# A change to a kernel

A Trainium2 kernel in Tile for eight cores. Each change is traced through the code before it is run; then its result is given, and at the end why.

## The inputs

From the reference program:

~~~python
kernel_name = 'mk_sandwich_d1_jaxref_r8_1efdc5'
~~~

The reference program's inputs, by name, type and shape, before any split over the cores:

~~~text
L0_attn_in_sequence_bwc: bfloat16 [2, 2048, 128]
L0_attn_projection_1nck: bfloat16 [1, 16, 128, 8]
L0_attn_halves: bfloat16 [16, 28]
L0_attn_diagonals_nk: bfloat16 [16, 8]
L0_attn_mixer_w: bfloat16 [128, 128]
L0_attn_mixer_b: bfloat16 [128]
L0_ffn_gate_w: bfloat16 [8, 128]
L0_ffn_beta: bfloat16 [8]
L0_ffn_gate_proj_w: bfloat16 [8, 128, 256]
L0_ffn_up_proj_w: bfloat16 [8, 128, 256]
L0_ffn_down_proj_w: bfloat16 [8, 256, 128]
L0_ffn_shared_gate_w: bfloat16 [1, 128, 256]
L0_ffn_shared_up_w: bfloat16 [1, 128, 256]
L0_ffn_shared_down_w: bfloat16 [1, 256, 128]
~~~

## The kernel

This version passes the check below.

~~~python
from contextlib import ExitStack
import ml_dtypes
import numpy as np
import concourse.bass as bass
from concourse import mybir
from concourse.libnrt import PhysicalAddress, get_dma_mask_from_physical
from concourse.replica_groups import logical_to_physical_core_id
A = mybir.AluOpType
F = mybir.ActivationFunctionType
X = mybir.AxisListType.X
bf = mybir.dt.bfloat16
f32 = mybir.dt.float32
E = mybir.EngineType
EPS = 1e-5
LAG = 16
KSEL = 2
CHUNKS = ((0,), (1,), (2,), (3,))
NC = len(CHUNKS)
TIE = 1e-6
def input_shard_spec():
    return {"L0_attn_in_sequence_bwc": ("core_a", ("core_b", "hbm"), None)}
def _consts():
    mask = np.kron(np.eye(16), np.ones((8, 8))).astype(np.float32)
    sym = np.zeros((8, 8, 36), np.float32)
    iu, ju = np.triu_indices(8, 1)
    for n, (i, j) in enumerate(zip(iu, ju)):
        sym[i, j, n] = 1
        sym[j, i, n] = 1
    for d in range(8):
        sym[d, d, 28 + d] = 1
    sym = np.tile(sym.reshape(8, 288), (16, 1))
    tie = np.tile(-TIE / 2 * np.arange(8, dtype=np.float32), (128, 1))
    s3 = np.zeros((128, 2), np.float32)
    s3[:, 1] = 1
    s3[1] = (1, -1)
    return np.concatenate([mask, sym, tie, s3], 1).astype(ml_dtypes.bfloat16)
def kernel(tc, ins, outs):
    nc = tc.nc
    x = ins["L0_attn_in_sequence_bwc"]
    out = outs[0]
    c1_d = nc.inline_tensor(_consts(), name="c1")
    V, S, P, T = nc.vector, nc.scalar, nc.gpsimd, nc.tensor
    mm = T.matmul
    with ExitStack() as es:
        sb = es.enter_context(tc.sbuf_pool(name="sb", bufs=1))
        wk = es.enter_context(tc.sbuf_pool(name="wk", bufs=2))
        fw = {
            n: es.enter_context(tc.sbuf_pool(name="f" + n, bufs=b)) for n, b in (("sg", 19), ("hh", 7), ("xet", 8))
        }
        psg = es.enter_context(tc.psum_pool(name="psg", bufs=2))
        psu = es.enter_context(tc.psum_pool(name="psu", bufs=2))
        psm = es.enter_context(tc.psum_pool(name="psm", bufs=2))
        psa = es.enter_context(tc.psum_pool(name="psa", bufs=1))
        es.enter_context(tc.manual_schedule(engines={E.PE, E.DVE, E.Activation, E.SP, E.Pool}))
        def pst(tag, shape, dt=f32):
            pool = {"pg": psg, "pu": psu, "pm": psm, "aa": psa, "ab": psa}[tag]
            return pool.tile(shape, dt, name=tag)
        def sbt(shape, dt, name):
            return sb.tile(shape, dt, name=name)
        def bc(ap, n):
            return ap.rearrange("p (t o) -> p t o", o=1).to_broadcast([128, ap.shape[1], n])
        qn = sbt([16, 128, 8], bf, "qn")
        nc.sync.dma_start(out=qn[:], in_=ins["L0_attn_projection_1nck"][0])
        xs = sbt([128, 4, 128], bf, "xs")
        nc.sync.dma_start(out=xs[:, 0:2], in_=x[0, 0:256].rearrange("(p t) c -> p t c", t=2))
        for t in (2, 3):
            nc.sync.dma_start(
                out=xs[:, t], in_=x[0, 128 * t : 128 * t + 128].rearrange("(a i) c -> i a c", i=2)
            )
        c1t = sbt([128, 426], bf, "c1t")
        nc.sync.dma_start(out=c1t[:], in_=c1_d[:, :])
        msk, sym, tie, s3 = c1t[:, 0:128], c1t[:, 128:416], c1t[:, 416:424], c1t[0:3, 424:426]
        hd = sbt([128, 36], bf, "hd")
        hv = ins["L0_attn_halves"][:, :].rearrange("n (o i) -> n o i", o=1).to_broadcast([16, 8, 28])
        dv = ins["L0_attn_diagonals_nk"][:, :].rearrange("n (o i) -> n o i", o=1).to_broadcast([16, 8, 8])
        nc.sync.dma_start(out=hd[:, 0:28], in_=hv)
        nc.sync.dma_start(out=hd[:, 28:36], in_=dv)
        gwt = sbt([128, 8], bf, "gwt")
        nc.sync.dma_start(out=gwt[:], in_=ins["L0_ffn_gate_w"][:, :].rearrange("e c -> c e"))
        wm = sbt([128, 128], bf, "wm")
        nc.sync.dma_start(out=wm[:], in_=ins["L0_attn_mixer_w"][:, :])
        bcol = sbt([128, 1], bf, "bcol")
        nc.sync.dma_start(out=bcol[:], in_=ins["L0_attn_mixer_b"][:].rearrange("(c o) -> c o", o=1))
        betat = sbt([128, 8], bf, "betat")
        nc.sync.dma_start(out=betat[:], in_=ins["L0_ffn_beta"][:].partition_broadcast(128))
        wg = sbt([128, 9, 256], bf, "wg")
        wu = sbt([128, 9, 256], bf, "wu")
        wd = sbt([128, 9, 2, 128], bf, "wd")
        nc.sync.dma_start(out=wg[:, 8], in_=ins["L0_ffn_shared_gate_w"][0])
        nc.sync.dma_start(out=wu[:, 8], in_=ins["L0_ffn_shared_up_w"][0])
        nc.sync.dma_start(out=wd[:, 8], in_=ins["L0_ffn_shared_down_w"][0].rearrange("(p j) h -> p j h", j=2))
        def load_experts(w, name, h):
            e = slice(h * 4, h * 4 + 4)
            pat = "e (p j) h -> p e j h" if w is wd else "e h m -> h e m"
            kw = {"j": 2} if w is wd else {}
            return nc.sync.dma_start(out=w[:, e], in_=ins[f"L0_ffn_{name}_proj_w"][e].rearrange(pat, **kw))
        warm = sbt([128, 128], bf, "warm")
        V.memset(warm[:], 0.5)
        idf = sbt([128, 128], f32, "idf")
        V.memset(idf[:], 0.0)
        P.affine_select(
            out=idf[:], in_=idf[:], compare_op=A.not_equal, fill=1.0, base=0,
            pattern=[[-1, 128]], channel_multiplier=1,
        )
        dum = sbt([128, 2], f32, "dum")
        V.memset(dum[:], 1.0)
        epst = sbt([128, 1], f32, "epst")
        V.memset(epst[:], EPS)
        nhalf = sbt([128, 4], f32, "nhalf")
        V.memset(nhalf[:], -0.5)
        S.activation(dum[:, 0:1], dum[:, 1:2], F.Sqrt)
        pid = nc.vector.partition_id()
        base = (pid // 4) * 4
        idt = sbt([128, 128], bf, "idt")
        V.tensor_copy(idt[:], idf[:])
        idb = idt[:]
        jg = sbt([128, 144], bf, "jg")
        V.tensor_scalar(jg[:, 0:128], idf[:], -1.0 / 128, None, A.add)
        jc = jg[:, 0:128]
        def keep_warm(tile, n):
            for _ in range(n):
                mm(tile, warm[:], warm[:], start=True, stop=True)
        dt0 = pst("ab", [128, 128])
        keep_warm(dt0[:], 16)
        cw = sbt([128, 4, 128], bf, "cw")
        P.memset(cw[:], 0.0)
        sall = sbt([128, 8, 8], f32, "sall")
        och = [sbt([128, len(ts), 128], bf, f"och{c}") for c, ts in enumerate(CHUNKS)]
        every = [sbt([(128, 64, 64)[i], 8, 2, 128], bf, f"ev{i}") for i in range(3)]
        cc = es.enter_context(
            tc.collective(
                replica_groups=[list(range(8))], shared_outs=[sall[:]] + [ev[:] for ev in every], sems=1 + NC
            )
        )
        xt = sbt([128, 4, 128], bf, "xt")
        q = sbt([128, 16, 8], bf, "q")
        pqn = pst("pu", [128, 8, 16], bf)
        for k in range(8):
            T.transpose(pqn[:, k], qn[:, :, k], idt[0:16, 0:16])
        keep_warm(dt0[:], 1)
        px = pst("pm", [128, 2, 128], bf)
        for i in range(2):
            T.transpose(px[:, i], xs[:, i], idb)
        S.copy(q[:], pqn[:].rearrange("c k n -> c n k"))
        S.copy(xt[:, 0:2], px[:])
        st = sbt([128, 4, 6], f32, "st")
        mv = sbt([128, 4, 2], f32, "mv")
        for t in range(2):
            V.bn_stats(st[:, t], xs[:, t])
        keep_warm(dt0[:], 2)
        qf = q[:].rearrange("c n k -> c (n k)")
        pq = pst("pu", [128, 128])
        mm(pq[:], jc, qf, start=True, stop=True)
        qhl = sbt([128, 2, 128], bf, "qhl")
        S.copy(qhl[:, 0], pq[:])
        px = [pst(tag, [128, 128], bf) for tag in ("pm", "aa")]
        T.transpose(px[0][:], xs[:, 2], idb)
        pqt = pst("pu", [128, 128])
        mm(pqt[:], qf, jc, start=True, stop=True)
        keep_warm(dt0[:], 1)
        S.copy(xt[:, 2], px[0][:])
        T.transpose(px[1][:], xs[:, 3], idb)
        S.copy(xt[:, 3], px[1][:])
        m1, v1 = mv[:, :, 0], mv[:, :, 1]
        v1e = sbt([128, 4], f32, "v1e")
        rr1 = sbt([128, 4], f32, "rr1")
        def spread_of(ts):
            V.tensor_scalar(v1e[:, ts], v1[:, ts], EPS, None, A.add)
            V.reciprocal(rr1[:, ts], v1e[:, ts])
        for t in range(2):
            V.bn_aggr(mv[:, t], st[:, t])
        V.bn_stats(st[:, 2], xs[:, 2])
        spread_of(slice(0, 2))
        V.bn_stats(st[:, 3], xs[:, 3])
        V.tensor_tensor(qhl[:, 1], pq[:], qhl[:, 0], A.subtract)
        for t in range(2, 4):
            V.bn_aggr(mv[:, t], st[:, t])
        spread_of(slice(2, 4))
        r1 = sbt([128, 4], f32, "r1")
        sd1 = sbt([128, 4], f32, "sd1")
        for ts in (slice(0, 2), slice(2, 4)):
            S.activation(r1[:, ts], rr1[:, ts], F.Sqrt)
        mp = sbt([128, 8, 36], bf, "mp")
        P.tensor_tensor(
            mp[:],
            sym.rearrange("p (j i) -> p j i", j=8),
            hd[:].rearrange("p (o i) -> p o i", o=1).to_broadcast([128, 8, 36]),
            A.mult,
        )
        pz = [pst("pg", [128, 2, 128]), pst("pg", [128, 1, 128]), pst("aa", [128, 1, 128])]
        zs = sbt([128, 4, 128], bf, "zs")
        for p, ts in zip((pz[:1], pz[1:]), ((0, 1), (2, 3))):
            for k in range(2):
                for t in ts:
                    mm(
                        p[(t - ts[0]) % len(p)][:, t if t < 2 else 0], xt[:, t], qhl[:, k],
                        start=(k == 0 and t != 1), stop=(k == 1 and t != 0),
                    )
        V.tensor_tensor(zs[:, 0:2], pz[0][:], bc(r1[:, 0:2], 128), A.mult)
        S.activation(zs[:, 2], pz[1][:, 0], F.Copy, scale=r1[:, 2:3])
        V.tensor_scalar(zs[:, 3], pz[2][:, 0], r1[:, 3:4], None, A.mult)
        S.activation(sd1[:], v1e[:], F.Sqrt)
        qct = sbt([128, 128], f32, "qct")
        S.copy(qct[:], pqt[:])
        sd3 = sbt([128, 4, 3], bf, "sd3")
        P.tensor_copy(sd3[:, :, 0], sd1[:])
        P.tensor_copy(sd3[:, :, 1], sd3[:, :, 0])
        P.tensor_tensor(sd3[:, :, 2], sd1[:], sd3[:, :, 0], A.subtract)
        keep_warm(dt0[:], 6)
        pt = pst("pm", [128, 128])
        for t in range(4):
            mm(pt[:], zs[:, t], zs[:, t], start=(t == 0), stop=(t == 3))
        keep_warm(dt0[:], 8)
        tm = sbt([128, 128], f32, "tm")
        V.tensor_tensor(tm[:], pt[:], msk, A.mult)
        sc = sbt([128, 8], f32, "sc")
        V.tensor_reduce(sc[:], tm[:].rearrange("p (n l) -> p l n", n=16), X, A.add)
        m8 = sbt([128, 8], f32, "m8")
        V.tensor_reduce(m8[:], mp[:], X, A.add)
        inc = cc.remote_dma_broadcast_einops(
            sall[:], sc[:], remote_sem=cc.sems[0], repeat="R p f -> S p R f"
        )
        cc.wait_inc(cc.sems[0], inc, acquire=[sall[:]])
        mbd = sbt([128, 16, 8], f32, "mbd")
        P.tensor_tensor(
            mbd[:],
            msk.rearrange("p (n l) -> p n l", n=16),
            m8[:].rearrange("p (o l) -> p o l", o=1).to_broadcast([128, 16, 8]),
            A.mult,
        )
        pgc = pst("pu", [128, 8])
        mm(pgc[:], jc, gwt[:], start=True, stop=True)
        S.activation(jg[:, 128:136], pgc[:], F.Copy, scale=0.5)
        V.scalar_tensor_tensor(jg[:, 136:144], pgc[:], 0.5, jg[:, 128:136], A.mult, A.subtract)
        psd = pst("aa", [3, 4, 128], bf)
        for t in range(4):
            T.transpose(psd[:, t], sd3[:, t], idb)
        sdt = sbt([3, 4, 128], bf, "sdt")
        S.copy(sdt[:], psd[:])
        e1 = sbt([128, 4], f32, "e1")
        P.tensor_scalar(e1[:], v1e[:], EPS, None, A.mult)
        bt = sbt([128, 8], f32, "bt")
        V.scalar_tensor_tensor(bt[:], betat[:], 0.5, tie, A.mult, A.add)
        pqm = pst("pu", [128, 128])
        mm(pqm[:], mbd[:].rearrange("p n l -> p (n l)"), qct[:], start=True, stop=True)
        keep_warm(dt0[:], 5)
        qmt = sbt([128, 128], f32, "qmt")
        S.copy(qmt[:], pqm[:])
        pw = pst("pu", [128, 136])
        mm(pw[:], wm[:], jg[:, 0:136], start=True, stop=False)
        mm(pw[:, 128:136], wm[:], jg[:, 136:144], start=False, stop=True)
        wma = sbt([128, 136], f32, "wma")
        S.copy(wma[:], pw[:])
        pb = pst("pu", [3, 136])
        s3f = sbt([3, 2], f32, "s3f")
        P.tensor_copy(s3f[:], s3)
        bh = sbt([3, 136], bf, "bh")
        b3c = bcol[:].to_broadcast([128, 3])
        mm(pb[:], b3c, jg[:, 0:136], start=True, stop=False)
        mm(pb[:, 128:136], b3c, jg[:, 136:144], start=False, stop=True)
        keep_warm(dt0[:], 3)
        S.copy(bh[:], pb[:])
        ssum = sbt([128, 8], f32, "ssum")
        ssum_i = V.tensor_reduce(ssum[:], sall[:, bass.ds(base, 4), :].rearrange("p r l -> p l r"), X, A.add)
        for h in range(2):
            for w, name in ((wg, "gate"), (wu, "up"), (wd, "down")):
                tc.add_manual_dep(
                    load_experts(w, name, h).ins,
                    ssum_i.ins.name,
                    mybir.DependencyInfo(mybir.DependencyClass.Sync, mybir.DependencyReason.DATA),
                    reason="exchange first",
                )
        sbd = sbt([128, 16, 8], f32, "sbd")
        V.tensor_tensor(
            sbd[:],
            msk.rearrange("p (n l) -> p n l", n=16),
            ssum[:].rearrange("p (o l) -> p o l", o=1).to_broadcast([128, 16, 8]),
            A.mult,
        )
        bs = sbt([3, 136], f32, "bs")
        V.tensor_scalar(bs[:], bh[:], s3f[:, 1:2], None, A.mult)
        b3 = sbt([3, 136], bf, "b3")
        V.scalar_tensor_tensor(b3[:], pb[:], s3f[:, 0:1], bs[:], A.mult, A.add)
        pv = pst("pm", [128, 136])
        mm(pv[:], sbd[:].rearrange("p n l -> p (n l)"), wma[:], start=True, stop=True)
        vv = sbt([128, 136], f32, "vv")
        S.copy(vv[:], pv[:])
        keep_warm(dt0[:], 6)
        pw2 = pst("pm", [128, 136])
        mm(pw2[:], qmt[:], vv[:], start=True, stop=True)
        pu_ = [pst(t, [128, 128]) for t in ("pg", "pu", "aa", "ab")]
        for t in range(4):
            mm(pu_[t][:], sdt[:, t], b3[:, 0:128], start=True, stop=False)
        dt2 = pst("pg", [128, 128])
        keep_warm(dt2[:], 3)
        w2 = sbt([128, 2, 136], bf, "w2")
        S.copy(w2[:, 0], pw2[:])
        V.tensor_tensor(w2[:, 1], pw2[:], w2[:, 0], A.subtract)
        pug = pst("pm", [128, 4, 8])
        for k in range(2):
            for t in range(4):
                mm(pu_[t][:], xt[:, t], w2[:, k, 0:128], start=False, stop=(k == 1))
        for t in range(4):
            for k in range(2):
                mm(pug[:, t], xt[:, t], w2[:, k, 128:136], start=(t == 0 and k == 0), stop=False)
        for t in range(4):
            mm(pug[:, t], sdt[:, t], b3[:, 128:136], start=False, stop=(t == 3))
        pxg = pst("pm", [128, 4, 8])
        for t in range(4):
            for k in range(2):
                mm(
                    pxg[:, t], xt[:, t], jg[:, 128 + 8 * k : 136 + 8 * k],
                    start=(t == 0 and k == 0), stop=(t == 3 and k == 1),
                )
        keep_warm(dt2[:], 20)
        ss = sbt([128, 4], f32, "ss")
        c2 = sbt([128, 4], f32, "c2")
        def square(t):
            ja = wk.tile([128, 128], f32, name="ja")
            S.activation(ja[:], pu_[t][:], F.Square, scale=128**-0.5, accum_out=ss[:, t : t + 1])
        def cov(t):
            jb = wk.tile([128, 128], f32, name="jb")
            V.scalar_tensor_tensor(
                jb[:], pu_[t][:], 1.0 / 64, xs[:, t], A.mult, A.mult, accum_out=c2[:, t : t + 1]
            )
        t4 = {n: sbt([128, 4], f32, n) for n in ("a4", "ra", "g1", "g2", "p4", "v3", "rv", "r2", "r3")}
        a4, ra, g1, g2, p4, v3, rv, r2, r3 = (t4[n] for n in ("a4", "ra", "g1", "g2", "p4", "v3", "rv", "r2", "r3"))
        xg, lg, lh, lr, lb, mx, sel, th = (
            sbt([128, 4, 8], f32, n) for n in ("xg", "lg", "lh", "lr", "lb", "mx", "sel", "th")
        )
        y1 = sbt([128, 4, 128], f32, "y1")
        x2 = sbt([128, 4, 128], bf, "x2")
        h, B = slice(0, 1), slice(1, 4)
        def make_y1(t):
            V.scalar_tensor_tensor(y1[:, t], pu_[t][:], r2[:, t : t + 1], xs[:, t], A.mult, A.add)
        def make_x2(eng, t):
            eng.tensor_scalar(x2[:, t], y1[:, t], m1[:, t : t + 1], r3[:, t : t + 1], A.subtract, A.mult)
        xb = [None] * NC
        def make_xt(c):
            pxt = pst("pg" if c == 0 else "pm", [128, 128], bf)
            T.transpose(pxt[:], x2[:, c], idb)
            if c == 0:
                keep_warm(dt2[:], 6)
            return pxt
        def make_xb(c, pxt=None):
            pxt = pxt or make_xt(c)
            xb[c] = sbt([128, 1, 128], bf, f"xb{c}")
            (V.tensor_copy if c < 1 else S.copy)(xb[c][:, 0], pxt[:])
        square(0)
        cov(2)
        V.tensor_tensor(a4[:, h], ss[:, h], e1[:, h], A.add)
        cov(3)
        V.reciprocal(ra[:, h], a4[:, h])
        square(1)
        square(2)
        S.activation(r2[:, h], ra[:, h], F.Sqrt)
        square(3)
        S.copy(xg[:], pxg[:])
        cov(0)
        V.scalar_tensor_tensor(g2[:, h], ss[:, h], ra[:, h], v1e[:, h], A.mult, A.add)
        cov(1)
        V.scalar_tensor_tensor(v3[:, h], c2[:, h], r2[:, h], g2[:, h], A.mult, A.add)
        V.tensor_tensor(a4[:, B], ss[:, B], e1[:, B], A.add)
        V.reciprocal(rv[:, h], v3[:, h])
        S.activation(r3[:, h], rv[:, h], F.Sqrt)
        V.reciprocal(ra[:, B], a4[:, B])
        S.activation(r2[:, B], ra[:, B], F.Sqrt)
        S.activation(dum[:, 0:1], dum[:, 1:2], F.Silu)
        P.tensor_tensor(g1[:, B], ss[:, B], ra[:, B], A.mult)
        P.tensor_tensor(g2[:, B], g1[:, B], v1e[:, B], A.add)
        make_y1(0)
        V.scalar_tensor_tensor(lg[:, 0], pug[:, 0], r2[:, h], xg[:, 0], A.mult, A.add)
        make_x2(V, 0)
        S.activation(th[:, 0], lg[:, 0], F.Tanh, scale=r3[:, h])
        V.tensor_tensor(p4[:, B], c2[:, B], r2[:, B], A.mult)
        V.scalar_tensor_tensor(lb[:, 0], lg[:, 0], r3[:, h], bt[:], A.mult, A.add)
        V.tensor_tensor(v3[:, B], p4[:, B], g2[:, B], A.add)
        for ts in (slice(1, 2), slice(2, 4)):
            P.tensor_tensor(r3[:, ts], v3[:, ts], nhalf[:, ts], A.pow)
        make_xb(0)
        V.max(mx[:, 0], lb[:, 0])
        V.tensor_tensor(lh[:, B], pug[:, B], bc(r2[:, B], 8), A.mult)
        V.tensor_scalar(sel[:, 0], lb[:, 0], mx[:, 0, 1:2], None, A.is_ge)
        make_y1(1)
        P.tensor_tensor(lg[:, B], lh[:, B], xg[:, B], A.add)
        P.tensor_tensor(lr[:, B], lg[:, B], bc(r3[:, B], 8), A.mult)
        P.tensor_tensor(
            lb[:, B], lr[:, B], bt[:].rearrange("p (o e) -> p o e", o=1).to_broadcast([128, 3, 8]), A.add
        )
        split = (((8,), (0, 1), (2, 3), (4, 5), (6, 7)), ((8, 0), (1, 2), (3, 4), (5, 6), (7,)))
        steps = [(c, es_) for c in range(NC) for es_ in split[c // 2]]
        steps[4], steps[5] = steps[5], steps[4]
        NS = len(steps)
        first = {c: min(n for n in range(NS) if steps[n][0] == c) for c in range(NC)}
        last = {c: max(n for n in range(NS) if steps[n][0] == c) for c in range(NC)}
        sgs, pus, xes, hhs = {}, {}, {}, {}
        acc = [None] * NC
        ct = sbt([128, 4, 128], bf, "ct")
        cbc = sbt([128, 8, 4, 128], bf, "cbc")
        def new(n, tile):
            c, es_ = steps[n]
            w = len(es_) * 2 * len(CHUNKS[c]) * 128
            return tile[:, 0:w].rearrange("p (k j t q) -> p k j t q", k=len(es_), j=2, t=len(CHUNKS[c]))
        def project(n, tag, w, rhs):
            pt_ = new(n, pst(tag, [128, 512]))
            for k, e in enumerate(steps[n][1]):
                for j in range(2):
                    mm(pt_[:, k, j], w[:, e, j::2], rhs[k], start=True, stop=True)
            return pt_
        def gate(n):
            c, es_ = steps[n]
            pg = project(n, "pg", wg, [xb[c][:]] * len(es_))
            sgs[n] = new(n, fw["sg"].tile([128, 512], bf, name="sg"))
            S.activation(sgs[n], pg, F.Silu)
        def up(n):
            pus[n] = project(n, "pm" if n > 8 and n % 3 == 0 else "pu", wu, xes[n])
        def hidden(n):
            hhs[n] = new(n, fw["hh"].tile([128, 512], bf, name="hh"))
            us = pus[n]
            if n == NS - 2:
                us = new(n, fw["hh"].tile([128, 512], bf, name="hh"))
                S.copy(us, pus[n])
                S.activation(dum[:, 0:1], dum[:, 1:2], F.Sqrt)
            V.tensor_tensor(hhs[n], sgs[n], us, A.mult)
        def by_pe(n):
            return 0 < n <= KSEL
        def scaled(n):
            c, es_ = steps[n]
            t0, nt = CHUNKS[c][0], len(CHUNKS[c])
            xes[n] = [xb[c][:]] * len(es_)
            routed = [e for e in es_ if e != 8]
            if not routed:
                return
            e0, ne = routed[0], len(routed)
            xet = fw["xet"].tile([128, ne, nt, 128], bf, name="xet")
            xin = xb[c][:].rearrange("p (o t) q -> p o t q", o=1).to_broadcast([128, ne, nt, 128])
            if by_pe(n) or n in (3, 5, 6, 7, 8):
                ps = pst("ab" if n == 2 else "pm", [128, ne, nt, 128])
                for k, e in enumerate(routed):
                    mm(
                        ps[:, k], idt[:, e : e + 1].to_broadcast([128, 128]), ct[:, t0 : t0 + nt],
                        start=True, stop=True,
                    )
            if by_pe(n):
                V.tensor_tensor(xet[:], ps[:], xin, A.mult)
            else:
                if n in (3, 5, 6, 7, 8):
                    S.copy(cbc[:, e0 : e0 + ne, t0 : t0 + nt], ps[:])
                P.tensor_tensor(xet[:], xin, cbc[:, e0 : e0 + ne, t0 : t0 + nt], A.mult)
            for k, e in enumerate(es_):
                if e != 8:
                    xes[n][k] = xet[:, e - e0]
        def spread(e, ts):
            nc.sync.dma_start(
                out=cbc[:, e, ts],
                in_=ct[e : e + 1, ts].rearrange("o (z t) q -> o z t q", z=1).to_broadcast(
                    [1, 128, ts.stop - ts.start, 128]
                ),
            )
        def down(n):
            c, es_ = steps[n]
            if n == first[c]:
                acc[c] = pst(("aa", "ab")[c % 2], [128, len(CHUNKS[c]), 128])
            for i in range(len(CHUNKS[c])):
                for k, e in enumerate(es_):
                    for j in range(2):
                        mm(
                            acc[c][:, i],
                            hhs[n][:, k, j, i],
                            wd[:, e, j],
                            start=(n == first[c] and i == 0 and k == 0 and j == 0),
                            stop=(n == last[c] and i == len(CHUNKS[c]) - 1 and k == len(es_) - 1 and j == 1),
                        )
        s4 = sbt([128, 4, 6], f32, "s4")
        v4 = sbt([128, 4, 2], f32, "v4")
        fc = sbt([128, 4, 128], f32, "fc")
        r4 = sbt([128, 4], f32, "r4")
        mr = sbt([128, 4], f32, "mr")
        ve = sbt([128, 4], f32, "ve")
        def norm(c, part):
            t = CHUNKS[c][0]
            col = slice(t, t + 1)
            if part == 0:
                V.bn_stats(s4[:, t], acc[c][:, 0])
            elif part == 1:
                V.bn_aggr(v4[:, t], s4[:, t])
            elif part == 2:
                V.tensor_scalar(ve[:, col], v4[:, t, 1:2], EPS, None, A.add)
            elif part == 3:
                P.tensor_tensor(r4[:, col], ve[:, col], nhalf[:, 0:1], A.pow)
            elif part == 4:
                S.activation(fc[:, t], acc[c][:, 0], F.Copy, scale=r4[:, col])
                S.activation(mr[:, col], v4[:, t, 0:1], F.Copy, scale=r4[:, col])
            elif c < 2:
                V.scalar_tensor_tensor(och[c][:, 0], fc[:, t], mr[:, col], y1[:, t], A.subtract, A.add)
            else:
                P.tensor_tensor(och[c][:, 0], fc[:, t], y1[:, t], A.add)
        out8 = out[:, :, :].rearrange("b (r n) h -> (b r) n h", r=4)
        def store(c):
            if c == 1:
                o = out8[:, 0:256].rearrange("r (p t) h -> p r t h", t=2)
            else:
                o = out8[:, 128 * c : 128 * c + 128].rearrange("r (a i) h -> a r i h", i=2)
            nc.sync.dma_start(out=o, in_=every[c - 1][:])
        def send(*cs):
            for arm in tc.SwitchCoreId([E.Pool, E.SP], n=128):
                r = arm.logical % 8
                phys = [
                    logical_to_physical_core_id(arm.logical - r + k, arm.node_id_4, trn_type="TRN2") for k in range(8)
                ]
                masks = [get_dma_mask_from_physical(p, phys[0]) for p in phys]
                home = PhysicalAddress.from_phys(phys[0], node_id=arm.node_id_4)
                total = sum(bin(m).count("1") for m in masks)
                for c in cs:
                    if c < 2:
                        pairs = [(every[0][:, r, c], och[c][:, 0])]
                    else:
                        pairs = [(every[c - 1][:, r, i], och[c][64 * i : 64 * i + 64, 0]) for i in range(2)]
                    for dst, src in pairs:
                        cc.remote_dma(
                            dst, src, remote_sem=cc.sems[1 + c],
                            pid=home.pnc, routing_id=home.rid, dma_engine_mask=masks[r],
                        )
                for c in cs:
                    if r == 0 and c > 0:
                        if c == 1:
                            cc.wait_inc(cc.sems[1], total, acquire=[every[0][:, :, 0]])
                        cc.wait_inc(
                            cc.sems[1 + c], total * (1 if c == 1 else 2),
                            acquire=[every[0][:, :, 1] if c == 1 else every[c - 1][:]],
                        )
                        store(c)
        def lead(n):
            return 5 if n < 6 else 4 if n < 10 else 3
        def downs(n):
            return range(n - 1, n) if 2 <= n < LAG else () if n == LAG else range(n - 2, n - 1) if n > LAG else ()
        def advance(n, xets):
            for k in range(xets + 1, min(n + 4 + (n >= last[1] + 2), NS - 1) + 1 if n >= 2 else 0):
                scaled(k)
                xets = k
            return xets
        scaled(0)
        gate(0)
        up(0)
        gate(1)
        V.scalar_tensor_tensor(cw[:, 0, 0:8], th[:, 0], 1.0, sel[:, 0], A.add, A.mult)
        make_x2(V, 1)
        pc = pst("pm", [128, 1, 128], bf)
        T.transpose(pc[:, 0], cw[:, 0], idb)
        V.tensor_scalar(ct[:, 0], pc[:, 0], 0.5, None, A.mult)
        make_y1(2)
        make_y1(3)
        gate(2)
        pxt = make_xt(1)
        make_xb(1, pxt)
        scaled(1)
        gate(3)
        for t in range(1, 4):
            V.max(mx[:, t], lb[:, t])
        hidden(0)
        V.tensor_tensor(sel[:, B], lb[:, B], mx[:, B, 1:2].to_broadcast([128, 3, 8]), A.is_ge)
        scaled(2)
        up(1)
        S.activation(th[:, B], lr[:, B], F.Tanh)
        V.scalar_tensor_tensor(cw[:, B, 0:8], th[:, B], 1.0, sel[:, B], A.add, A.mult)
        scaled(3)
        scaled(4)
        gate(4)
        scaled(5)
        gate(5)
        up(2)
        hidden(1)
        pc = pst("pm", [128, 3, 128], bf)
        for t in range(3):
            T.transpose(pc[:, t], cw[:, t + 1], idb)
        V.tensor_scalar(ct[:, B], pc[:], 0.5, None, A.mult)
        down(0)
        make_x2(P, 2)
        hidden(2)
        for e, t in ((6, 1), (7, 1), (0, 2), (1, 2), (2, 2), (3, 2), (4, 2), (5, 2)):
            spread(e, slice(t, 4))
        gates, xets = 5, 5
        for n in range(NS):
            if n == 9:
                make_xb(3)
            if n == 4:
                make_x2(P, 3)
            if n == last[0] + 3:
                norm(0, 2)
            if n > 4:
                xets = advance(n, xets)
            for c in range(3):
                if n == last[c] + 2:
                    norm(c, 0)
            if 2 <= n < NS - 1:
                up(n + 1)
                hidden(n + 1)
            if n <= 4:
                xets = advance(n, xets)
            if n == 4:
                make_xb(2)
            if n == last[0] + 2:
                norm(0, 1)
            if n == last[1] + 2:
                norm(1, 1)
                norm(1, 2)
                norm(1, 3)
            if n == last[1] + 4:
                norm(0, 5)
            if n == last[1] + 5:
                norm(1, 5)
                send(0, 1)
            if n == last[2] + 2:
                norm(2, 1)
                P.tensor_scalar(ve[:, 2:3], v4[:, 2, 1:2], EPS, None, A.add)
                norm(2, 3)
            if n == last[2] + 4:
                V.tensor_scalar(fc[:, 2], acc[2][:, 0], v4[:, 2, 0:1], r4[:, 2:3], A.subtract, A.mult)
                norm(2, 5)
            for k in downs(n):
                down(k)
            while gates < min(n + lead(n), NS - 1):
                gates += 1
                gate(gates)
            if n == last[0] + 3:
                norm(0, 3)
                norm(0, 4)
            if n == last[1] + 3:
                norm(1, 4)
        down(NS - 2)
        down(NS - 1)
        c = NC - 1
        norm(c, 0)
        norm(c, 1)
        S.activation(r4[:, 3:4], v4[:, 3, 1:2], F.Sqrt, bias=epst[:])
        V.tensor_scalar(fc[:, 3], acc[c][:, 0], v4[:, 3, 0:1], None, A.subtract)
        V.reciprocal(r4[:, 3:4], r4[:, 3:4])
        V.scalar_tensor_tensor(och[c][:, 0], fc[:, 3], r4[:, 3:4], y1[:, 3], A.mult, A.add)
        send(2, 3)
~~~

## The check

Each version is built for the chip and then run in the instruction-level simulator with its race detector on. The run must end, and the outputs must be finite and agree with the reference within bounds. A version can fail by a data race, a semaphore race, a deadlock, NaN or inf, wrong values, a read of memory that it has not written, or a refusal by the build. The simulator fills memory that was never written with NaN and refuses most reads of bytes that still belong to an earlier tile. Tile gives a tile its slot at its first write; tiles of one tag take their slots in the order in which the code first writes them, while other ready work may be reordered; a deadlock over slots is found when the kernel is built.

## Change 1, to the kernel above

~~~diff
--- before.py
+++ after.py
@@ -241,11 +241,6 @@
         P.tensor_scalar(e1[:], v1e[:], EPS, None, A.mult)
         bt = sbt([128, 8], f32, "bt")
         V.scalar_tensor_tensor(bt[:], betat[:], 0.5, tie, A.mult, A.add)
-        pqm = pst("pu", [128, 128])
-        mm(pqm[:], mbd[:].rearrange("p n l -> p (n l)"), qct[:], start=True, stop=True)
-        keep_warm(dt0[:], 5)
-        qmt = sbt([128, 128], f32, "qmt")
-        S.copy(qmt[:], pqm[:])
         pw = pst("pu", [128, 136])
         mm(pw[:], wm[:], jg[:, 0:136], start=True, stop=False)
         mm(pw[:, 128:136], wm[:], jg[:, 136:144], start=False, stop=True)
@@ -260,6 +255,11 @@
         mm(pb[:, 128:136], b3c, jg[:, 136:144], start=False, stop=True)
         keep_warm(dt0[:], 3)
         S.copy(bh[:], pb[:])
+        pqm = pst("pg", [128, 128])
+        mm(pqm[:], mbd[:].rearrange("p n l -> p (n l)"), qct[:], start=True, stop=True)
+        keep_warm(dt0[:], 5)
+        qmt = sbt([128, 128], f32, "qmt")
+        S.copy(qmt[:], pqm[:])
         ssum = sbt([128, 8], f32, "ssum")
         ssum_i = V.tensor_reduce(ssum[:], sall[:, bass.ds(base, 4), :].rearrange("p r l -> p l r"), X, A.add)
         for h in range(2):
~~~

### Trace

1. Hunk 1 deletes, between `bt` and `pw`, the tile `pqm` (tag `pu`, [128,128] f32), its matmul `mbd` × `qct`, five warm matmuls into `dt0`, and the ACT copy into `qmt`. Hunk 2 writes the same lines after `S.copy(bh[:], pb[:])` and before `ssum`, with `pqm` now under tag `pg`. No shape, index, collective semaphore or SBUF tile differs.

2. Who first reads `qmt`? The only reader is `mm(pw2[:], qmt[:], vv[:], ...)`, written after `vv`, `sbd` and `pv`. The new position of `S.copy(qmt[:], pqm[:])` is still before it, so the writer keeps its place ahead of the reader under the same name. Its inputs are `qct`, copied by ACT long before, and `mbd`, written by Pool before both positions. Nothing is read unwritten.

3. Slots of `pg` (bufs 2). Old first writes: `pz[0]`, `pz[1]`, `pu_[0]`, `dt2`, the transpose of `make_xt(0)`, then gates. New: `pz[0]` slot 0, `pz[1]` slot 1, `pqm` slot 0, `pu_[0]` slot 1, `dt2` slot 0, then `make_xt(0)`.
 - `pqm` needs `pz[0]` released. Its last reader is `V.tensor_tensor(zs[:, 0:2], pz[0][:], ...)`, which PE itself has already required through the `zs` matmuls into `pt`.
 - `pu_[0]` needs `pz[1]` released: `S.activation(zs[:, 2], pz[1][:, 0], ...)`, likewise early.
 - `dt2` needs `pqm` released by the `qmt` copy. `pw2` precedes `dt2` on PE and already waits for that copy.
 - `make_xt(0)` needs one of `pu_[0]` and `dt2` free. `dt2` is still used by `keep_warm(dt2[:], 6)` after that transpose, so the slot must be that of `pu_[0]`, slot 1. Its last reader is `make_y1(0)`, before `make_x2(V, 0)`, whose result the transpose reads. No circular wait arises. Later gates see the same release events with the slot numbers exchanged, and no line names a slot.

4. Slots of `pu` (bufs 2). New order: `pqn` 0, `pq` 1, `pqt` 0, `pgc` 1, `pw` 0, `pb` 1, `pu_[1]` 0, then `up(0)`.
 - `pw` waits for the copy into `qct`, written earlier on ACT.
 - `pb` waits for both readers of `pgc`, which write `jg[:, 128:144]`; the `pw` matmuls already consume those.
 - `pu_[1]` waits for `S.copy(wma[:], pw[:])`, which `pv` already needed.
 - `up(0)` can use the slot of `pb`, last read when `b3` is made, itself an input of the `pu_` matmuls. Every release precedes its need.

5. Can the in-order queues of PE, ACT, DVE and Pool lock? PE runs `pgc`, `psd`, `pw`, `pb`, `pqm`, `pv`, `pw2`. ACT runs `jg`, `sdt`, `wma`, `bh`, `qmt`, `vv`. The two orders match pair by pair: `bh` needs only `pb`, and `qmt` only `pqm`. DVE runs the second half of `jg`, `bt`, `ssum`, `sbd`, `bs`, `b3`; `bs` needs `bh`, which needs no later DVE result. Pool makes `mbd` before `s3f` in both versions, so `pqm` waits on nothing after it. No cycle is found.

6. Does accumulation suffer? The Trainium skill's PSUM page says a first matmul clears bits over the whole 2 KiB bank. `pqm` opens and closes in one matmul in a `pg` bank, while no group is open there: the `pz` groups are closed and read, and `pu_[0]` opens afterwards in the other bank. The two-part groups of `pw` and `pb` sit in `pu` banks and are not interleaved with `pqm`.

7. Bank conflicts and capacity. While ACT reads `pqm`, PE writes `dt0` (tag `ab`) and `pv` (tag `pm`), both in other banks. `dt0` is warmed before `pu_[3]` takes `ab`, as its last `keep_warm(dt0[:], 6)` stays earlier. A `pg` slot already holds [128,512] f32 gates, so a 512-byte row adds nothing; 2+2+2+1+1 makes 8 banks still.

8. Operands: fp32 matmul into PSUM and an ACT read into SBUF, with the same dtypes as before. Values are the same arithmetic in another bank.

9. The riskiest new access is `pqm` taking a third turn in `pg` ahead of `pu_[0]` and `dt2`; it is closed by the `qmt` copy, which `pw2` already awaits before `dt2` starts. The forecast is that the version passes.

Verdict before the run: it passes the check (chance of passing: 95 in 100).

### Result

The version passed the check.

## Why change 1 passed

A near version deadlocked:

~~~text
concourse.bass_interp.DeadlockException: Deadlock detected!
Tile ab_334 (needed by I-335, InstMatmult from kernel.py::259) is waiting for a slot of tag 'ab' (without tag= or offset=, a tile's tag is its name) of pool 'psa' (bufs=1); all of that tag's slots are held by ab_168.
If the tiles on a line above must be live at the same time, raise bufs= for their tag or give some of them another tag.
Core 0, ins I-336, InstMatmult from kernel.py::122 deadlocked waiting for instruction I-335, InstMatmult from kernel.py::259 to start in instruction I-336
[cut]
~~~

From that version to this one:

~~~diff
--- before.py
+++ after.py
@@ -256,5 +256,5 @@
         keep_warm(dt0[:], 3)
         S.copy(bh[:], pb[:])
-        pqm = pst("ab", [128, 128])
+        pqm = pst("pg", [128, 128])
         mm(pqm[:], mbd[:].rearrange("p n l -> p (n l)"), qct[:], start=True, stop=True)
         keep_warm(dt0[:], 5)
~~~

The place that could most easily break is the pool tag given to the moved `pqm`. Five warm matmuls into `dt0` follow its matmul on PE, and `dt0`, made by `pst("ab", [128, 128])`, holds the only slot of `psa`'s tag `ab` until its last `keep_warm(dt0[:], 6)`, just before `pw2`.

The near version asked for `ab`. Its message says the new `ab` tile, needed by a matmul, waits for a slot while the only one is held by an earlier `ab` tile, which is `dt0`, the only `ab` tile the code writes before it; the next PE instruction, I-336 from the `mm` line of `keep_warm`, is the first of `keep_warm(dt0[:], 5)` and waits for that matmul to start. The old tile cannot be released before its later warm matmuls run, and those stand behind the blocked matmul in PE's manual order.

The passing line is `pqm = pst("pg", [128, 128])`. `pg` has two slots. The two earlier `pg` tiles, `pz[0]` and `pz[1]`, are read into `zs`, which PE consumed for `pt` long before, so a slot is free. `dt2`, the second `pg` tile after `pqm`, needs `pqm` released; `S.copy(qmt[:], pqm[:])` does that, and the `pw2` matmul, which reads `qmt`, stands before `dt2`'s first write. The rule on slots comes from the message and the code.

On a chip. No chip run of this version is shown, and a pass in the simulator leaves that open.

The trace in hindsight. The forecast was right. Step 3 decided it: the `pg` turns close, with `pz[0]` and `pz[1]` drained through `zs` and `dt2` behind `pw2`. Step 7 touched the `ab` holder, noting that `dt0` is warmed until its last `keep_warm(dt0[:], 6)`, without needing it for `pg`.

Recounted: `pg` 2, `pu` 2, `pm` 2, `aa` 1 and `ab` 1 make 8 banks; the [128, 128] f32 row is 512 bytes; the `pu` order `pqn`, `pq`, `pqt`, `pgc`, `pw`, `pb`, `pu_[1]` alternates as written. The pass settles the doubts of steps 3 to 5 about circular waits in the build and simulator.

To carry over. When a PSUM tile is moved or retagged under a manual schedule, list the tiles that hold its tag's slots at that point and, where they hold all of them, check that for at least one of them the last use on the same engine does not come after the new tile's first write.
